# A change to a kernel

A Trainium2 kernel in raw Bass. Each change is traced through the code before it is run; then its result is given, and at the end why.

## The inputs

From the reference program:

~~~python
kernel_name = 'mk_gnn_preln_d4_gnn_r8_08bdc2'
~~~

The reference program's inputs, by name, type and shape:

~~~text
x: float32 [12500, 128]
src: int32 [212500]
dst: int32 [212500]
edge_attr_16: float32 [212500, 16]
L0_gnn_W1: float32 [128, 128]
L0_gnn_a_src1: float32 [4, 32]
L0_gnn_a_dst1: float32 [4, 32]
L0_gnn_b1: float32 [128]
L0_gnn_W2: float32 [128, 128]
L0_gnn_a_src2: float32 [1, 128]
L0_gnn_a_dst2: float32 [1, 128]
L0_gnn_b2: float32 [128]
L1_gnn_eW1: float32 [272, 128]
L1_gnn_eb1: float32 [128]
L1_gnn_eW2: float32 [128, 128]
L1_gnn_eb2: float32 [128]
L1_gnn_nW1: float32 [256, 128]
L1_gnn_nb1: float32 [128]
L1_gnn_nW2: float32 [128, 128]
L1_gnn_nb2: float32 [128]
L2_gnn_W1: float32 [128, 128]
L2_gnn_b1: float32 [128]
L2_gnn_g1: float32 [128]
L2_gnn_be1: float32 [128]
L2_gnn_W2: float32 [128, 128]
L2_gnn_b2: float32 [128]
L2_gnn_g2: float32 [128]
L2_gnn_be2: float32 [128]
L2_gnn_Wf: float32 [128, 128]
L2_gnn_bf: float32 [128]
L3_gnn_gamma: float32 [128]
L3_gnn_beta: float32 [128]
L3_gnn_W_self: float32 [128, 128]
L3_gnn_W_neigh: float32 [128, 128]
L3_gnn_b: float32 [128]
~~~

## The kernel

This version passes the check below. Parts that the changes do not touch are left out, as marked.

~~~python
from contextlib import ExitStack
import concourse.bass as bass
from concourse import mybir
F32 = mybir.dt.float32
I32 = mybir.dt.int32
BF16 = mybir.dt.bfloat16
ALU = mybir.AluOpType
ACT = mybir.ActivationFunctionType
AX_X = mybir.AxisListType.X
P = 128
N = 12500
E = 212500
D = 128
NT = (N + P - 1) // P
NP = NT * P
WIN = NP + P
ROW = 1664
G = ROW // P
K = G * P
EP = K * P
LAST = E - (P - 1) * ROW
GRP = 7
GW = GRP * P
NG = NT // GRP
HALF = 8
EI = K // (2 * HALF)
BT = 32
NBT = K // BT
HEADS = 4
HID = 32
SLOPE = 0.2
BIG = 1e30
EPS = 1e-5
LEAD = 64
BW = 112
# ... lines 36 to 45 left out
        self.sem, self.at = sem, at
    def after(self, n):
        return n + self.at
    def passed(self, n):
        self.at += n
def build(nc, t, out, stop=99):
    ctx = ExitStack()
    with ctx:
        ctx.enter_context(nc.allow_non_contiguous_dma(reason="columns of one element a row, all short"))
        def sb(name, shape, dt=F32):
            return ctx.enter_context(nc.sbuf_tensor(name, shape, dt))
# ... lines 57 to 66 left out
        ald_e = dram("ald_e", (K * HEADS, P))
# ... lines 68 to 76 left out
        attr_d = dram("attr_d", (EP, 16))
# ... lines 78 to 88 left out
        F = sb("F", [P, WIN])
        srcT = sb("srcT", [P, K + BT], I32)
        locT = sb("locT", [P, K])
        ebi = sb("ebi", [1, K], I32)
        wk = sb("wk", [P, 6 * GW])
        wts = sb("wts", [P, 7 * P])
        ident = sb("ident", [P, P])
        iota_row = sb("iota_row", [P, P])
# ... lines 97 to 111 left out
        PS = ctx.enter_context(nc.psum_tensor("PS", [P, 8 * 512], F32))
        def bank(b, w=512):
            return PS[:, b * 512:b * 512 + w]
# ... lines 115 to 121 left out
        idx_ready = sig("idx_ready")
        onehot_ready = sig("onehot_ready")
        scaled = sig("scaled")
        summed = sig("summed")
        added = sig("added")
# ... lines 127 to 131 left out
        loads = sig("loads")
# ... lines 133 to 151 left out
        packed, turned, loc_rows, softmax_step, exped, w_turned, w_ready, ends_kept, pieces_kept, ald_in = (
# ... lines 153 to 155 left out
        idx_taken = sig("idx_taken")
        spread = sig("spread", 0)
        picked = sig("picked", 0)
        half_in = [sig(f"half_in{b}", 0) for b in range(2)]
# ... lines 160 to 187 left out
        with nc.Block() as block:
# ... lines 189 to 222 left out
            def _(v):
# ... lines 224 to 250 left out
                ends = same_ends[:, :].rearrange("p (g e) -> p g e", e=2)
# ... lines 252 to 300 left out
        rows = wk[:, 8 * P:8 * P + 2 * GRP * P].bitcast(I32)
        with nc.Block() as block:
# ... lines 303 to 349 left out
            def _(act):
# ... lines 351 to 360 left out
                act.activation(wk[0:NT, 4 * P:5 * P], wk[0:NT, 4 * P:5 * P], ACT.Sqrt).then_inc(act_a.sem, 1)
            @block.tensor
            def _(pe):
                pe.wait_ge(dve_c.sem, dve_c.after(1))
                pe.transpose(PS[0:NT, 0:P], cnt2, ident[:, :]).then_inc(pe_a.sem, 1)
                pe.wait_ge(dve_c.sem, dve_c.after(4))
                pe.transpose(PS[:, 1024:1024 + NT], wk[0:NT, 5 * P:6 * P], ident[0:NT, 0:NT])
                pe.transpose(PS[:, 2048:2048 + NT], wk[0:NT, 3 * P:4 * P], ident[0:NT, 0:NT]).then_inc(pe_a.sem, 1)
            @block.sync
            def _(sp):
                for a in range(2):
                    sp.wait_ge(dve_a.sem, dve_a.after((2 + 3 * a) * (GRP + 1)))
                    sp.dma_start(whole_rows[a][0:WIN, :].rearrange("(p i) d -> p (i d)", p=P).rearrange("p (m c) -> p m c", m=2),
                                 F[:, 0:WIN // 2].unsqueeze(1).broadcast_to([P, 2, WIN // 2])).then_inc(tables_zero.sem, 16)
                sp.wait_ge(dve_a.sem, dve_a.after(8 * (GRP + 1)))
                m = KT // FILL
                sp.dma_start(rec_d.rearrange("(p m j) w -> p m (j w)", p=P, m=m),
                             empty.unsqueeze(1).broadcast_to([P, m, FILL * RW])).then_inc(tables_zero.sem, 16)
                sp.wait_ge(dve_c.sem, dve_c.after(2))
                sp.dma_start(start_d[0:NP].rearrange("(i p) -> i p", p=P), wk[0:NT, P:2 * P]).then_inc(loads.sem, 16)
                sp.dma_start(flat(start_d[NP:NP + P]), wk[0:1, 0:P]).then_inc(loads.sem, 16)
                sp.wait_ge(loads.sem, loads.after(32))
                sp.dma_start(wk[0:NT, 2 * P:3 * P], start_d[1:NP + 1].rearrange("(i p) -> i p", p=P)).then_inc(loads2.sem, 16)
                sp.wait_ge(dve_c.sem, dve_c.after(4))
                sp.dma_start(dinv_d.rearrange("(i p) -> i p", p=P), wk[0:NT, 5 * P:6 * P]).then_inc(stores.sem, 16)
# ... lines 386 to 389 left out
            def _(pool):
                with pool.Fori(0, NG // 2) as i:
                    for b in range(2):
                        pool.wait_ge(idx_ready.sem, idx_ready.after(i * 2 + b + 1))
                        pool.wait_ge(dve_b.sem, dve_b.after(i * (2 * GRP)))
                        pool.sem_inc(idx_taken.sem, 1)
                        for j in range(GRP):
                            pool.indirect_dma_start(rows[:, (b * GRP + j) * P:(b * GRP + j + 1) * P], None, dst_d,
                                                    bass.IndirectOffsetOnAxis(idx[:, b * HALF + j:b * HALF + j + 1], 0))\
                                .then_inc(half_in[b].sem, 16)
# ... lines 400 to 404 left out
        def row_stats(v, src, q):
            for j in range(GRP):
                c = q * GRP + j
                v.bn_stats(st6[:, bass.ds(c * 6, 6)], src[:, bass.ds(c * D, D)]).then_inc(dve_s.sem, 1)
        def stats_of(v, src, q):
            for j in range(GRP):
                c = q * GRP + j
                v.bn_stats(st6[:, c * 6:c * 6 + 6], src[:, c * D:(c + 1) * D]).then_inc(dve_s.sem, 1)
# ... lines 413 to 431 left out
        def norm_on_act(act, src, dst, q, func, done):
            for c in range(q * GRP, (q + 1) * GRP):
                last = act.activation(dst[:, c * D:(c + 1) * D], src[:, c * D:(c + 1) * D], func,
                                      scale=rstd[:, c:c + 1], bias=nmr[:, c:c + 1])
            last.then_inc(done.sem, 1)
        def layer_norm(src, dst, have_stats=False, next_stats=False):
            on_dve = [] if next_stats else [q for q in range(NG) if q % 2]
            with nc.Block() as block:
                @block.vector
                def _(v):
# ... lines 442 to 445 left out
                    for n, q in enumerate(on_dve):
                        sg, dg = (group(a[:, q * GW:(q + 1) * GW]) for a in (src, dst))
                        m3, r3 = (a[:, q * GRP:(q + 1) * GRP].unsqueeze(2).broadcast_to([P, GRP, D]) for a in (mean, rstd))
                        v.tensor_tensor(dg, sg, m3, ALU.subtract).then_inc(dve_c.sem, 1)
# ... lines 450 to 475 left out
        def tile_of(buf, j, w=P):
            return buf[:, j * w:(j + 1) * w]
# ... lines 478 to 480 left out
        def project(weight, table, from_f=False, bias=None, scale=False, init_f=False, al=None, heads=0,
# ... lines 482 to 484 left out
            with nc.Block() as block:
# ... lines 486 to 530 left out
                def _(act):
                    for q in range(NG):
# ... lines 533 to 536 left out
                        if not from_f:
                            act.copy(hT[b], psT).then_inc(act_a.sem, 1)
                        else:
                            act.activation(hT[b], grp(F, q), **act_f).then_inc(act_a.sem, 1)
                @block.vector
                def _(v):
                    def self_terms(q):
                        v.wait_ge(pe_c.sem, pe_c.after(q + 1))
                        v.tensor_copy(grp(F, q), psI).then_inc(dve_c.sem, 1)
                    for q in range(NG):
# ... lines 547 to 558 left out
                        if al is not None:
                            c = 3072 + b * 512
                            both = PS[:, c:c + GRP * 2 * heads].rearrange("p (i h) -> p i h", h=2 * heads)
                            cols = slice(q * GRP * heads, (q + 1) * GRP * heads)
# ... lines 563 to 570 left out
                def _(sp):
                    for q in range(NG):
                        sp.wait_ge(dve_a.sem, dve_a.after(q + 1))
                        sp.dma_start(rows_of(table, q), group(ost[q % 2])).then_inc(half_out[q % 2].sem, 16)
# ... lines 575 to 597 left out
        QUAD = 4
        gbuf = [wk[:, j * P:(j + 1) * P] for j in range(2 * HALF)]
        onehot = [wk[:, (2 * HALF + j) * P:(2 * HALF + j + 1) * P] for j in range(2 * HALF)]
        iota_ps = PS[:, 7 * 512:7 * 512 + P]
        in_tiles_of = lambda a: a.rearrange("p (j c) -> p j c", c=P)
        def onehots_of(v, k0, dst, w=P, loc=None):
            loc = locT[:, k0:k0 + HALF] if loc is None else loc
            return v.tensor_tensor(dst, iota_ps[:, 0:w].unsqueeze(1).broadcast_to([P, HALF, w]),
                                   loc.unsqueeze(2).broadcast_to([P, HALF, w]), ALU.is_equal)
        def first_nodes(k0):
            return nc.values_load_multi_w_load_instructions(
                ebi[0:1, k0:k0 + HALF], engines=[mybir.EngineType.DVE], min_val=0, max_val=NP,
                skip_runtime_bounds_check_because="dst holds node numbers")[1]
        def aggregate(table, loading=()):
            NH, NBK = K // HALF, 6
            with nc.Block() as block:
                @block.sync
                def _(sp):
                    for dst, src in loading:
                        sp.dma_start(dst, src).then_inc(loads.sem, 16)
# ... lines 618 to 620 left out
                def _(pool):
                    for h in range(NH):
                        if h >= 2:
                            pool.wait_ge(summed.sem, summed.after(2 * h - 2))
                        for j in range(HALF):
                            k = h * HALF + j
                            pool.indirect_dma_start(gbuf[k % (2 * HALF)], None, table, bass.IndirectOffsetOnAxis(srcT[:, k:k + 1], 0))\
                                .then_inc(gathered[k // QUAD % 4].sem, 16)
                @block.tensor
                def _(pe):
                    for g in range(K // QUAD):
                        pe.wait_ge(gathered[g % 4].sem, gathered[g % 4].after((g // 4 + 1) * 16 * QUAD))
                        if g % 2 == 0:
                            pe.wait_ge(onehot_ready.sem, onehot_ready.after(g // 2 + 1))
                        if g >= NBK:
                            pe.wait_ge(added.sem, added.after((g - NBK + 1) * QUAD))
                        for u in range(QUAD):
                            j = (g * QUAD + u) % (2 * HALF)
                            last = pe.matmul(tile_of(bank(g % NBK), u), gbuf[j], onehot[j], start=True, stop=True)
                        last.then_inc(summed.sem, 1)
                @block.vector
                def _(v):
                    def make(h):
                        if h >= 2:
                            v.wait_ge(summed.sem, summed.after(2 * h - 2))
                        at_h = (2 + h % 2) * HALF * P
                        onehots_of(v, h * HALF, in_tiles_of(wk[:, at_h:at_h + HALF * P])).then_inc(onehot_ready.sem, 1)
                    linker(v)(v.tensor_copy(iota_ps, iota_row[:, :]))
                    make(0)
                    make(1)
                    for h in range(NH):
                        first_dst = first_nodes(h * HALF)
                        for j in range(HALF):
                            k = h * HALF + j
                            cols = F[:, bass.ds(first_dst[j], P)]
                            if j % QUAD == 0:
                                v.wait_ge(summed.sem, summed.after(k // QUAD + 1))
                            if k > 0:
                                v.wait_ge(added.sem, added.after(k))
                            v.tensor_tensor(cols, cols, tile_of(bank(k // QUAD % NBK), k % QUAD), ALU.add).then_inc(added.sem, 1)
                        if h + 2 < NH:
                            make(h + 2)
            for s in gathered[0:4]:
                s.passed(16 * QUAD * (K // QUAD // 4))
            summed.passed(K // QUAD)
            added.passed(K)
            onehot_ready.passed(NH)
            loads.passed(16 * len(loading))
        def attention(heads, table, ald_table, ex, whole_rows):
            R = heads * BT
            TW = D + heads
            raw = hs[:, 0:ROW * heads]
            held = [F[:, h * ROW:(h + 1) * ROW] for h in range(heads)]
            same = hs[:, ROW * HEADS:ROW * (HEADS + 1)]
            alh = wk[:, 0:heads]
            first_dst = wk[:, P:P + 1].bitcast(I32)
            gt = [hs[:, s * BT * TW:(s + 1) * BT * TW].rearrange("p (j f) -> p j f", f=TW) for s in range(2)]
            kept = hs[:, NP - 2 * K:]
            used = [2 * HALF * P]
            def in_wk(width):
# ... lines 681 to 692 stand in the diff
                    pool.wait_ge(loads.sem, loads.after(32))
                    pool.sem_inc(idx_taken.sem, 1)
                    pool.indirect_dma_start(alh, None, ald_table,
                                            bass.IndirectOffsetOnAxis(first_dst, 0)).then_inc(picked.sem, 16)
                @block.sync
                def _(sp):
                    sp.dma_start(same, same_d).then_inc(loads.sem, 16)
                    sp.dma_start(first_dst, dst_d.rearrange("(p g) c -> p (g c)", p=P)[:, 0:1]).then_inc(loads.sem, 16)
                    sp.dma_start(raw, ex.rearrange("(p j) h -> p (j h)", p=P)).then_inc(ald_in.sem, 16)
                    rows = ald_e[0:K * heads, :].rearrange("(g u h j) c -> u h j g c", u=P // BT, h=heads, j=BT)
                    for h in range(heads):
                        sp.wait_ge(dve_a.sem, dve_a.after(h + 1))
                        for u in range(P // BT):
                            sp.dma_start(rows[u, h], held[h][u * BT:(u + 1) * BT, :].rearrange("j (g c) -> j g c", c=P))\
                                .then_inc(stores.sem, 16)
                    sp.wait_ge(stores.sem, stores.after(16 * heads * (P // BT)))
                @block.vector
                def _(v):
                    v.wait_ge(picked.sem, picked.after(16))
                    v.wait_ge(ald_in.sem, ald_in.after(16))
                    for h in range(heads):
                        ad = raw.rearrange("p (j h) -> p j h", h=heads)[:, :, h]
                        v.tensor_tensor_scan(held[h], same, ad, alh[:, h:h + 1], ALU.mult, ALU.add).then_inc(dve_a.sem, 1)
            loads.passed(32)
            picked.passed(16)
            ald_in.passed(16)
            dve_a.passed(heads)
# ... lines 720 to 912 stand in the diff
            used = [0]
            sq = in_wk(heads * NBT)
            pieces, runs, sums = in_wk(heads * WD), in_wk(heads * WD), in_wk(heads * WD)
            t1, cut, cut_next, carry, crow = (in_wk(w) for w in (WD, WD, WD, 4 * HEADS, 3 * P))
            crow = crow[0:HEADS, :]
            zh = [pieces[:, h * WD:(h + 1) * WD] for h in range(heads)]
            runh = [runs[:, h * WD:(h + 1) * WD] for h in range(heads)]
            in_tiles = lambda a: a.rearrange("p (h g e) -> p h g e", g=G, e=2)
            alone = same_ends[:, :].rearrange("p (g e) -> p g e", e=2)[:, :, 1]
            spread_c = in_wk(2 * K)
            coef = spread_c.rearrange("p (g e c) -> p g e c", e=2, c=P)
            run = spread_c
            weighed, keep_b = hs[:, 0:2 * K], hs[:, 2 * K:4 * K]
            piece_rows = weighed.rearrange("p (m f) -> p m f", f=D)
            whole = [hs[:, 2 * K + b * GW:2 * K + (b + 1) * GW] for b in range(2)]
            with nc.Block() as block:
                @block.sync
                def _(sp):
                    sp.dma_start(keep_b, row(keep_d).broadcast_to([P, 2 * K])).then_inc(loads.sem, 16)
                    for u in range(P // BT):
                        for h in range(heads):
                            sp.dma_start(sq[u * BT:(u + 1) * BT, h * NBT:(h + 1) * NBT].rearrange("j (g w) -> j g w", w=4),
                                         ends[h * BT:(h + 1) * BT, :].rearrange("j (g u w) -> j g u w", u=P // BT, w=4)[:, :, u])\
                                .then_inc(loads.sem, 16)
                    sp.wait_ge(loads.sem, loads.after(16 * (1 + heads * (P // BT))))
                @block.vector
                def _(v):
                    link = linker(v)
                    link(v.tensor_scalar(cut, same_ends[:, :], -1.0, BIG, ALU.add, ALU.mult))
                    link(v.tensor_copy(cut_next[:, 0:WD - 1], cut[:, 1:]))
                    link(v.tensor_scalar(cut_next[:, WD - 1:WD], link_next[:, :], -1.0, BIG, ALU.add, ALU.mult))
                    v.wait_ge(loads.sem, loads.after(16 * (1 + heads * (P // BT))))
                    for h in range(heads):
                        of_w = sq[:, h * NBT:(h + 1) * NBT].rearrange("p (g w e) -> p g w e", w=2, e=2)
                        v.tensor_copy(in_tiles(pieces)[:, h], of_w[:, :, 0])
                        link(v.tensor_copy(in_tiles(sums)[:, h], of_w[:, :, 1]))
                        link(v.tensor_scalar(t1[:, 0:G], alone, -1.0, -1.0, ALU.mult, ALU.subtract))
                        link(v.tensor_tensor(in_tiles(sums)[:, h, :, 1], in_tiles(sums)[:, h, :, 1], t1[:, 0:G], ALU.mult))
            loads.passed(16 * (1 + heads * (P // BT)))
            def carries(v, link, whole, backward, keep_op, keep, none):
                link(v.tensor_copy(carry[:, HEADS:HEADS + heads], whole.broadcast_to([P, heads])))
                v.nop().then_inc(dve_b.sem, 1)
                v.wait_ge(pe_b.sem, pe_b.after(keep["n"] + 1))
                link(v.memset(crow[0:heads, :], none))
                if keep_op == ALU.mult:
                    link(v.tensor_copy(crow[0:heads, 0:P], PS[0:heads, 512:512 + P]))
                else:
                    link(v.tensor_scalar(crow[0:heads, 0:P], PS[0:heads, 512:512 + P], -1.0, BIG, ALU.add, ALU.mult))
                op1 = ALU.add if keep_op == ALU.mult else ALU.max
                if backward:
                    link(v.tensor_tensor_scan(crow[0:heads, P:2 * P][:, ::-1], crow[0:heads, 0:P][:, ::-1],
                                              PS[0:heads, 0:P][:, ::-1], none, keep_op, op1))
                    into = crow[0:heads, P + 1:2 * P + 1]
                else:
                    link(v.tensor_tensor_scan(crow[0:heads, P + 1:2 * P + 1], crow[0:heads, 0:P], PS[0:heads, 0:P],
# ... lines 968 to 972 left out
                link(v.tensor_copy(carry[:, 0:heads], PS[:, 1024:1024 + heads]))
# ... lines 974 to 1018 left out
            with nc.Block() as block:
                @block.scalar
                def _(act):
                    act.activation(pieces, pieces, ACT.Exp).then_inc(act_a.sem, 1)
# ... lines 1023 to 1028 left out
            with nc.Block() as block:
                @block.tensor
                def _(pe):
                    pe.wait_ge(dve_b.sem, dve_b.after(1))
                    for n in range(2 * G):
                        if n >= 8:
                            pe.wait_ge(dve_c.sem, dve_c.after(n - 7))
                        pe.transpose(bank(n % 8, P), coef[:, n // 2, n % 2], ident[:, :]).then_inc(pe_a.sem, 1)
                    pe.wait_ge(dve_b.sem, dve_b.after(2))
                    for n in range(2 * G):
                        pe.wait_ge(dve_c.sem, dve_c.after(2 * G + n - 7))
                        pe.transpose(bank(n % 8, P), run[:, n * P:(n + 1) * P], ident[:, :]).then_inc(pe_a.sem, 1)
                @block.vector
                def _(v):
# ... lines 1043 to 1048 left out
                    for n in range(2 * G):
                        g, e = n // 2, n % 2
                        v.wait_ge(pe_a.sem, pe_a.after(n + 1))
                        v.tensor_tensor(weighed.rearrange("p (t n) -> p t n", n=2 * G)[:, :, n],
                                        kept[:, e * K + g * P:e * K + (g + 1) * P], bank(n % 8, P), ALU.mult).then_inc(dve_c.sem, 1)
# ... lines 1054 to 1057 left out
                    for n in range(2 * G):
                        v.wait_ge(pe_a.sem, pe_a.after(2 * G + n + 1))
                        v.tensor_copy(piece_rows[:, n], bank(n % 8, P)).then_inc(dve_c.sem, 1)
                @block.gpsimd
                def _(pool):
# ... lines 1063 to 1067 left out
                    pool.sem_inc(idx_taken.sem, 1)
# ... lines 1069 to 1072 left out
            with nc.Block() as block:
# ... lines 1074 to 1091 left out
                def _(v):
                    with v.Fori(0, NG // 2) as i:
                        for b in range(2):
                            q = i * 2 + b
                            cols = F[:, bass.ds(q * GW, GW)]
                            v.wait_ge(pe_a.sem, pe_a.after(q + 1))
                            v.tensor_tensor(cols, cols, psA[b], ALU.add).then_inc(dve_a.sem, 1)
# ... lines 1099 to 1102 left out
        def load_weights(items, rows=()):
            with nc.Block() as block:
                @block.sync
                def _(sp):
                    for dst, s in items:
                        sp.dma_start(dst, s).then_inc(loads.sem, 16)
                    sp.wait_ge(loads.sem, loads.after(16 * len(items)))
            loads.passed(16 * len(items))
        def attention_columns(w_sb, wt_sb, a_sb, al_sb, heads):
            with nc.Block() as block:
                @block.tensor
                def _(pe):
                    pe.transpose(bank(0, P), w_sb, ident[:, :]).then_inc(pe_a.sem, 1)
                    pe.wait_ge(dve_a.sem, dve_a.after(1))
                    pe.matmul(bank(1, 2 * heads), wt_sb, a_sb, start=True, stop=True).then_inc(pe_a.sem, 1)
                @block.vector
                def _(v):
                    v.wait_ge(pe_a.sem, pe_a.after(1))
                    v.tensor_copy(wt_sb, bank(0, P)).then_inc(dve_a.sem, 1)
# ... lines 1122 to 1170 left out
        with nc.Block() as block:
# ... lines 1172 to 1178 left out
            def _(pe):
                pe.wait_ge(dve_a.sem, dve_a.after(1))
                pe.matmul(bank(7, NB), ones, tally, start=True, stop=True).then_inc(pe_a.sem, 1)
# ... lines 1182 to 1226 left out
        with nc.Block() as block:
            @block.sync
            def _(sp):
                per = P // HALF // 4
                with sp.Fori(0, G) as g:
                    with sp.Fori(0, per) as m:
                        for r in range(4):
                            sp.wait_ge(packed.sem, packed.after(((g * per + m) * 4 + r) * 2 + 1))
# ... lines 1235 to 1238 left out
            def _(act):
                with act.Fori(0, RB // 4) as i:
                    for r in range(4):
                        k0 = i * (4 * HALF) + r * HALF
# ... lines 1243 to 1246 left out
            def _(v):
# ... lines 1248 to 1251 left out
                with v.Fori(0, RB // 4) as i:
                    for r in range(4):
                        n = i * 4 + r
                        k0 = n * HALF
# ... lines 1256 to 1398 left out
        at_base = lambda n, eng: nc.values_load_multi_w_load_instructions(
            bases[0:1, bass.ds(n * RQ, RQ)], engines=[eng], min_val=0, max_val=NP,
            skip_runtime_bounds_check_because="the table holds first nodes of buckets")[1]
        with nc.Block() as block:
# ... lines 1403 to 1426 left out
            def steps(eng, step):
# ... lines 1428 to 1437 left out
            def _(v):
                def step(n, s, h):
                    if inside(n, -1):
                        d = (s - 1) % 2
                        v.wait_ge(pe_m.sem, pe_m.after(n))
                        v.wait_ge(pe_s.sem, pe_s.after(n - 2))
                        v.tensor_tensor(msg[d].rearrange("p (u f) -> p u f", f=P), bank(4 + d).rearrange("p (u f) -> p u f", f=P),
                                        every(bias_b[1], RQ), ALU.add).then_inc(z2_ready.sem, 1)
                    if inside(n, -2):
                        d = s % 2
                        first = at_base(n - 2, mybir.EngineType.DVE)
                        v.wait_ge(pe_s.sem, pe_s.after(n - 1))
                        for u in range(RQ):
                            cols = F[:, bass.ds(first[u], BW)]
                            v.wait_ge(added.sem, added.after((n - 2) * RQ + u))
                            v.tensor_tensor(cols, cols, PS[:, (6 + d) * 512 + u * BW:(6 + d) * 512 + (u + 1) * BW], ALU.add)\
                                .then_inc(added.sem, 1)
                    if inside(n, 2):
                        s2 = (s + 2) % 4
                        v.wait_ge(rec_in[s2].sem, rec_in[s2].after((round_of(n, h, s, 2) + 1) * 16))
                        v.wait_ge(pe_s.sem, pe_s.after(n - 1))
                        for u in range(RQ):
                            c = u * CW
                            last = v.tensor_scalar(comb[s2][:, c:c + BW], iota_row[:, 0:BW], comb[s2][:, c + P + 1:c + P + 2], None,
                                                   ALU.is_equal)
                        last.then_inc(onehot_ready.sem, 1)
                steps(v, step)
            @block.tensor
            def _(pe):
                def step(n, s, h):
                    d = s % 2
                    if inside(n, 0):
                        pe.wait_ge(turned_in.sem, turned_in.after(n + 1))
                        pe.wait_ge(win_in[s].sem, win_in[s].after((h + 1) * (16 * RQ)))
                        pe.wait_ge(got[s].sem, got[s].after((h + 1) * (16 * RQ)))
                        pe.wait_ge(h1_ready.sem, h1_ready.after(n - 1))
                        for u in range(RQ):
                            z = tile_of(bank(d), u)
                            pe.matmul(z, tile_of(b_rows[s], u), ident[:, :], is_transpose=True, start=True, stop=False)
                            last = pe.matmul(z, tile_of(a_win[s], u), tile_of(combT[d], u), start=False, stop=True)
                        last.then_inc(pe_z.sem, 1)
                    if inside(n, 1):
                        s1 = (s + 1) % 4
                        pe.wait_ge(onehot_ready.sem, onehot_ready.after(n + 2))
                        pe.wait_ge(rec_in[s1].sem, rec_in[s1].after((round_of(n, h, s, 1) + 1) * 16))
                        pe.wait_ge(turned_in.sem, turned_in.after(n))
                        for u in range(RQ):
                            last = pe.transpose(tile_of(bank(2 + s1 % 2), u), comb[s1][:, u * CW:u * CW + P], ident[:, :])
                        last.then_inc(pe_t.sem, 1)
                    if inside(n, -1):
                        d1 = (s - 1) % 2
                        pe.wait_ge(h1_ready.sem, h1_ready.after(n))
                        pe.wait_ge(z2_ready.sem, z2_ready.after(n - 2))
                        for u in range(RQ):
                            last = pe.matmul(tile_of(bank(4 + d1), u), tile_of(h1[d1], u), W[2], start=True, stop=True)
                        last.then_inc(pe_m.sem, 1)
                    if inside(n, -2):
                        s2 = (s - 2) % 4
                        pe.wait_ge(msg_ready.sem, msg_ready.after(n - 1))
                        pe.wait_ge(added.sem, added.after((n - 3) * RQ))
                        for u in range(RQ):
                            c = (6 + d) * 512 + u * BW
                            last = pe.matmul(PS[:, c:c + BW], tile_of(msg[d], u), comb[s2][:, u * CW:u * CW + BW],
                                             start=True, stop=True)
                        last.then_inc(pe_s.sem, 1)
                steps(pe, step)
            @block.scalar
            def _(act):
                def step(n, s, h):
                    if inside(n, 1):
                        d1 = (s + 1) % 2
                        act.wait_ge(pe_t.sem, pe_t.after(n + 2))
                        act.wait_ge(pe_z.sem, pe_z.after(n))
                        act.copy(combT[d1], bank(2 + d1)).then_inc(turned_in.sem, 1)
                    if inside(n, 0):
                        d = s % 2
                        act.wait_ge(pe_z.sem, pe_z.after(n + 1))
                        act.wait_ge(pe_m.sem, pe_m.after(n - 1))
                        act.activation(h1[d], bank(d), ACT.Silu).then_inc(h1_ready.sem, 1)
                    if inside(n, -1):
                        d = (s - 1) % 2
                        act.wait_ge(z2_ready.sem, z2_ready.after(n))
                        act.activation(msg[d], msg[d], ACT.Silu).then_inc(msg_ready.sem, 1)
# ... lines 1521 to 1796 left out
~~~

## The check

Each version is built for the chip and then run in the instruction-level simulator with its race detector on. The run must end, and the outputs must be finite and agree with the reference within bounds. A version can fail by a data race, a semaphore race, a deadlock, NaN or inf, wrong values, a read of memory that it has not written, or a refusal by the build. The simulator fills memory that was never written with NaN and refuses most reads of bytes that still belong to an earlier tile.

## Change 1, to the kernel above

~~~diff
--- before.py
+++ after.py
@@ -681,12 +681,11 @@
                 used[0] += width
                 return wk[:, used[0] - width:used[0]]
             onehot = [wk[:, j * P:(j + 1) * P] for j in range(2 * HALF)]
-            bidx = [in_wk(BT).bitcast(I32) for _ in range(2)]
             pack_al, pack_loc, loc_r, ald_r, z, t1, p_r, w_r, same_r = (in_wk(P) for _ in range(9))
             md, cut_r, w_c, ends = in_wk(2 * P), in_wk(P + 1), in_wk(P), in_wk(NBT * 4)
             m_r, d_r = md[:, 0:P], md[:, P:2 * P]
             heads_of = lambda a: a[:, 0:R].rearrange("p (h j) -> p h j", j=BT)
-            w_psum = lambda s: bank(6 + s if heads > 1 else 6, P)
+            w_psum = lambda s: bank(6 + s, P)
             with nc.Block() as block:
                 @block.gpsimd
                 def _(pool):
@@ -720,193 +719,169 @@
             stores.passed(16 * heads * (P // BT))
             MASKS, SUMMED_AL, LOGITS, MAX, SHIFTED, SUM, WEIGHTS, STEPS = 2, 3, 4, 6, 7, 9, 11, 11
             QH = BT // HALF
+            QB = BT // QUAD
+            RING = 3
             NATTR = 50
             ATTR = E // NATTR
+            iota_g = PS[:, 3 * 512:3 * 512 + P]
+            in_bank = lambda g: bank(g % RING)
             with nc.Block() as block:
                 @block.scalar
                 def _(act):
-                    act.copy(bidx[0], srcT[:, 0:BT]).then_inc(idx_ready.sem, 1)
-                    with act.Fori(0, NBT // 2) as i:
-                        for s in range(2):
-                            n = i * 2 + s
-                            act.wait_ge(half_in[1 - s].sem, half_in[1 - s].after((i + s) * (16 * BT)))
-                            act.copy(bidx[1 - s], srcT[:, bass.ds((n + 1) * BT, BT)]).then_inc(idx_ready.sem, 1)
+                    for n in range(NBT):
+                        s = n % 2
+                        if n > 0:
                             act.wait_ge(turned.sem, turned.after(n * 2))
-                            act.copy(heads_of(pack_loc), locT[:, bass.ds(n * BT, BT)].unsqueeze(1).broadcast_to([P, heads, BT]))\
-                                .then_inc(packed.sem, 1)
-                            act.wait_ge(turned.sem, turned.after(n * 2 + 1))
+                        act.copy(heads_of(pack_loc), locT[:, n * BT:(n + 1) * BT].unsqueeze(1).broadcast_to([P, heads, BT]))\
+                            .then_inc(packed.sem, 1)
+                        act.wait_ge(turned.sem, turned.after(n * 2 + 1))
+                        if n > 0:
                             act.wait_ge(softmax_step.sem, softmax_step.after((n - 1) * STEPS + MASKS))
-                            act.copy(loc_r[0:R, :], bank(4, P)[0:R, :]).then_inc(loc_rows.sem, 1)
-                            act.wait_ge(half_in[s].sem, half_in[s].after((i + 1) * (16 * BT)))
-                            act.copy(heads_of(pack_al), gt[s][:, :, D:].rearrange("p j h -> p h j")).then_inc(packed.sem, 1)
-                            act.wait_ge(softmax_step.sem, softmax_step.after(n * STEPS + SHIFTED))
-                            act.activation(p_r[0:R, :], p_r[0:R, :], ACT.Exp).then_inc(exped.sem, 1)
-                            act.wait_ge(softmax_step.sem, softmax_step.after(n * STEPS + SUM))
-                            act.copy(ends[0:R, bass.ds(n * 4, 4)].rearrange("p (w e) -> p w e", e=2),
-                                     md[0:R, :].rearrange("p (w c) -> p w c", c=P)[:, :, 0:P:P - 1]).then_inc(ends_kept.sem, 1)
-                            if heads == 1:
-                                act.wait_ge(w_turned.sem, w_turned.after(n + 1))
-                                act.copy(w_c[:, 0:R], bank(6, R)).then_inc(w_ready.sem, 1)
-                            for h in range(QH):
-                                q = n * QH + h
-                                act.wait_ge(summed.sem, summed.after(q + 1))
-                                act.copy(kept.rearrange("p (e k) -> p k e", e=2)[:, bass.ds(q * HALF, HALF), :],
-                                         PS[:, h % 2 * 1024:(h % 2 + 1) * 1024].rearrange("p (j c) -> p j c", c=P)[:, :, 0:P:P - 1])\
-                                    .then_inc(pieces_kept.sem, 1)
+                        act.copy(loc_r[0:R, :], bank(4, P)[0:R, :]).then_inc(loc_rows.sem, 1)
+                        act.wait_ge(half_in[s].sem, half_in[s].after((n // 2 + 1) * (16 * BT)))
+                        act.copy(heads_of(pack_al), gt[s][:, :, D:].rearrange("p j h -> p h j")).then_inc(packed.sem, 1)
+                        act.wait_ge(softmax_step.sem, softmax_step.after(n * STEPS + SHIFTED))
+                        act.activation(p_r[0:R, :], p_r[0:R, :], ACT.Exp).then_inc(exped.sem, 1)
+                        act.wait_ge(softmax_step.sem, softmax_step.after(n * STEPS + SUM))
+                        act.copy(ends[0:R, n * 4:n * 4 + 4].rearrange("p (w e) -> p w e", e=2),
+                                 md[0:R, :].rearrange("p (w c) -> p w c", c=P)[:, :, 0:P:P - 1]).then_inc(ends_kept.sem, 1)
+                        for g in range(n * QB, (n + 1) * QB):
+                            act.wait_ge(summed.sem, summed.after(g + 1))
+                            act.copy(kept.rearrange("p (e k) -> p k e", e=2)[:, g * QUAD:(g + 1) * QUAD, :],
+                                     in_bank(g).rearrange("p (j c) -> p j c", c=P)[:, :, 0:P:P - 1]).then_inc(pieces_kept.sem, 1)
                 @block.gpsimd
                 def _(pool):
-                    with pool.Fori(0, NBT // 2) as i:
-                        for s in range(2):
-                            n = i * 2 + s
-                            pool.wait_ge(idx_ready.sem, idx_ready.after(n + 1))
-                            for h in range(QH):
-                                pool.wait_ge(summed.sem, summed.after(n * QH + h - 2 * QH + 1))
-                                pool.sem_inc(idx_taken.sem, 1)
-                                for j in range(h * HALF, (h + 1) * HALF):
-                                    pool.indirect_dma_start(gt[s][:, j, :], None, table,
-                                                            bass.IndirectOffsetOnAxis(bidx[s][:, j:j + 1], 0))\
-                                        .then_inc(half_in[s].sem, 16)
+                    for n in range(NBT):
+                        for h in range(QH):
+                            if n >= 2:
+                                pool.wait_ge(summed.sem, summed.after((n - 2) * QB + 2 * h + 2))
+                            for j in range(h * HALF, (h + 1) * HALF):
+                                pool.indirect_dma_start(gt[n % 2][:, j, :], None, table,
+                                                        bass.IndirectOffsetOnAxis(srcT[:, n * BT + j:n * BT + j + 1], 0))\
+                                    .then_inc(half_in[n % 2].sem, 16)
                 @block.sync
                 def _(sp):
-                    def al_d(n):
-                        sp.wait_ge(softmax_step.sem, softmax_step.after((n - 1) * STEPS + SUMMED_AL))
-                        sp.dma_start(ald_r[0:R, :], ald_e[bass.ds(n * R, R), :]).then_inc(ald_in.sem, 16)
-                    def attributes(n):
-                        rows = bass.ds(n * ATTR, ATTR)
-                        sp.dma_start(attr_d[rows, :].rearrange("(a b) d -> a (b d)", a=10),
-                                     t["edge_attr_16"][rows, :].rearrange("(a b) d -> a (b d)", a=10)).then_inc(loads.sem, 16)
-                    if heads > 1:
-                        with sp.Fori(0, NATTR) as n:
-                            al_d(n)
-                            attributes(n)
-                        for n in range(NATTR, NBT):
-                            al_d(n)
-                    else:
-                        with sp.Fori(0, NBT) as n:
-                            al_d(n)
+                    for n in range(NBT):
+                        if n > 0:
+                            sp.wait_ge(softmax_step.sem, softmax_step.after((n - 1) * STEPS + SUMMED_AL))
+                        sp.dma_start(ald_r[0:R, :], ald_e[n * R:(n + 1) * R, :]).then_inc(ald_in.sem, 16)
+                        if heads > 1 and n < NATTR:
+                            rows = slice(n * ATTR, (n + 1) * ATTR)
+                            sp.dma_start(attr_d[rows, :].rearrange("(a b) d -> a (b d)", a=10),
+                                         t["edge_attr_16"][rows, :].rearrange("(a b) d -> a (b d)", a=10)).then_inc(loads.sem, 16)
                     sp.wait_ge(ald_in.sem, ald_in.after(16 * NBT))
                     if heads > 1:
                         sp.wait_ge(loads.sem, loads.after(16 * NATTR))
                 @block.tensor
                 def _(pe):
-                    with pe.Fori(0, NBT // 2) as i:
-                        for s in range(2):
-                            n = i * 2 + s
-                            pe.wait_ge(packed.sem, packed.after(2 * n + 1))
+                    for n in range(NBT):
+                        s = n % 2
+                        pe.wait_ge(packed.sem, packed.after(2 * n + 1))
+                        if n > 0:
                             pe.wait_ge(loc_rows.sem, loc_rows.after(n))
-                            pe.transpose(bank(4, P)[0:R, :], pack_loc[:, 0:R], ident[:, :]).then_inc(turned.sem, 1)
-                            pe.wait_ge(packed.sem, packed.after(2 * n + 2))
+                        pe.transpose(bank(4, P)[0:R, :], pack_loc[:, 0:R], ident[:, :]).then_inc(turned.sem, 1)
+                        pe.wait_ge(packed.sem, packed.after(2 * n + 2))
+                        if n > 0:
                             pe.wait_ge(softmax_step.sem, softmax_step.after((n - 1) * STEPS + SUMMED_AL))
-                            pe.transpose(bank(5, P)[0:R, :], pack_al[:, 0:R], ident[:, :]).then_inc(turned.sem, 1)
-                            pe.wait_ge(softmax_step.sem, softmax_step.after(n * STEPS + WEIGHTS))
-                            if heads == 1:
-                                pe.wait_ge(w_ready.sem, w_ready.after(n))
-                            else:
-                                pe.wait_ge(scaled.sem, scaled.after((n - 1) * BT))
-                            pe.transpose(w_psum(s), w_r, ident[:, :]).then_inc(w_turned.sem, 1)
-                            for h in range(QH):
-                                b, q = h % 2, n * QH + h
-                                pe.wait_ge(added.sem, added.after((q - 1) * HALF))
-                                pe.wait_ge(pieces_kept.sem, pieces_kept.after(q - 1))
-                                for j in range(HALF):
-                                    if heads > 1:
-                                        pe.wait_ge(scaled.sem, scaled.after(q * HALF + j + 1))
-                                    pe.wait_ge(onehot_ready.sem, onehot_ready.after(q * HALF + j + 1))
-                                    last = pe.matmul(PS[:, (b * HALF + j) * P:(b * HALF + j + 1) * P],
-                                                     gt[s][:, h * HALF + j, 0:D], onehot[b * HALF + j], start=True, stop=True)
-                                last.then_inc(summed.sem, 1)
+                        pe.transpose(bank(5, P)[0:R, :], pack_al[:, 0:R], ident[:, :]).then_inc(turned.sem, 1)
+                        pe.wait_ge(softmax_step.sem, softmax_step.after(n * STEPS + WEIGHTS))
+                        if n > 0:
+                            pe.wait_ge(scaled.sem, scaled.after(n * QH - 1))
+                        pe.transpose(w_psum(s), w_r, ident[:, :]).then_inc(w_turned.sem, 1)
+                        for g in range(n * QB, (n + 1) * QB):
+                            if g >= RING:
+                                pe.wait_ge(added.sem, added.after((g - RING + 1) * QUAD))
+                                pe.wait_ge(pieces_kept.sem, pieces_kept.after(g - RING + 1))
+                            if g % 2 == 0:
+                                pe.wait_ge(onehot_ready.sem, onehot_ready.after(g // 2 + 1))
+                                pe.wait_ge(scaled.sem, scaled.after(g // 2 + 1))
+                            for u in range(QUAD):
+                                j = g % QB * QUAD + u
+                                last = pe.matmul(tile_of(in_bank(g), u), gt[s][:, j, 0:D], onehot[j % (2 * HALF)], start=True, stop=True)
+                            last.then_inc(summed.sem, 1)
                 @block.vector
                 def _(v):
                     v.memset(same_r[0:R, 0:1], 0.0)
                     v.memset(w_r, 0.0)
                     v.memset(cut_r[0:R, 0:1], -BIG)
                     v.memset(cut_r[0:R, P:P + 1], -BIG)
+                    v.tensor_copy(iota_g, iota_row[:, :])
                     linker(v)(v.memset(F[:, :], 0.0))
-                    with v.Fori(0, NBT // 2) as i:
-                        for s in range(2):
-                            n = i * 2 + s
-                            def onehots(h):
-                                v.wait_ge(summed.sem, summed.after(n * QH + h - 1))
-                                for j in range(h * HALF, (h + 1) * HALF):
-                                    w, op = (w_c[:, j:j + 1], ALU.mult) if heads == 1 else (None, ALU.bypass)
-                                    v.tensor_scalar(onehot[j % (2 * HALF)], iota_row[:, :], locT[:, bass.ds(n * BT + j, 1)], w,
-                                                    ALU.is_equal, op).then_inc(onehot_ready.sem, 1)
-                            def scale(h):
-                                for j in range(h * HALF, (h + 1) * HALF):
-                                    g3 = gt[s][:, j, 0:D].rearrange("p (h d) -> p h d", h=heads)
-                                    w3 = heads_of(w_psum(s))[:, :, j:j + 1].broadcast_to([P, heads, D // heads])
-                                    v.tensor_tensor(g3, g3, w3, ALU.mult).then_inc(scaled.sem, 1)
-                            def add(h):
-                                k0 = n * BT + h * HALF
-                                _, first_dst = nc.values_load_multi_w_load_instructions(
-                                    ebi[0:1, bass.ds(k0, HALF)], engines=[mybir.EngineType.DVE], min_val=0, max_val=NP,
-                                    skip_runtime_bounds_check_because="dst holds node numbers")
-                                v.wait_ge(pieces_kept.sem, pieces_kept.after(n * QH + h + 1))
-                                for j in range(HALF):
-                                    cols = F[:, bass.ds(first_dst[j] + 1, P - 2)]
-                                    v.wait_ge(added.sem, added.after(k0 + j))
-                                    c = (h % 2 * HALF + j) * P
-                                    v.tensor_tensor(cols, cols, PS[:, c + 1:c + P - 1], ALU.add).then_inc(added.sem, 1)
-                            steps = [0]
-                            def step(ins):
-                                steps[0] += 1
-                                ins.then_inc(softmax_step.sem, 1)
-                                v.wait_ge(softmax_step.sem, softmax_step.after(n * STEPS + steps[0]))
-                            v.wait_ge(loc_rows.sem, loc_rows.after(n + 1))
-                            step(v.tensor_tensor(same_r[0:R, 1:], loc_r[0:R, 1:], loc_r[0:R, :-1], ALU.is_equal))
-                            step(v.tensor_scalar(cut_r[0:R, 1:P], same_r[0:R, 1:], -1.0, BIG, ALU.add, ALU.mult))
-                            if heads > 1:
-                                onehots(0)
-                            v.wait_ge(turned.sem, turned.after(2 * n + 2))
-                            v.wait_ge(ald_in.sem, ald_in.after((n + 1) * 16))
-                            step(v.tensor_tensor(z[0:R, :], bank(5, P)[0:R, :], ald_r[0:R, :], ALU.add))
-                            step(v.scalar_tensor_tensor(z[0:R, :], z[0:R, :], SLOPE, z[0:R, :], ALU.mult, ALU.max))
-                            step(v.tensor_tensor_scan(t1[0:R, :], cut_r[0:R, 0:P], z[0:R, :], -BIG, ALU.add, ALU.max))
+                    for n in range(NBT):
+                        s = n % 2
+                        def onehots(h):
+                            q = n * QH + h
+                            if q >= 2:
+                                v.wait_ge(summed.sem, summed.after(2 * q - 2))
+                            loc = locT[:, q * HALF:(q + 1) * HALF]
+                            v.tensor_tensor(wk[:, q % 2 * HALF * P:(q % 2 + 1) * HALF * P].rearrange("p (j c) -> p j c", c=P),
+                                            iota_g.unsqueeze(1).broadcast_to([P, HALF, P]),
+                                            loc.unsqueeze(2).broadcast_to([P, HALF, P]), ALU.is_equal).then_inc(onehot_ready.sem, 1)
+                        def scale(h):
+                            g4 = gt[s][:, h * HALF:(h + 1) * HALF, 0:D].rearrange("p j (h d) -> p j h d", h=heads)
+                            w4 = w_psum(s)[:, 0:R].rearrange("p (h j) -> p j h", j=BT)[:, h * HALF:(h + 1) * HALF, :]
+                            v.tensor_tensor(g4, g4, w4.unsqueeze(3).broadcast_to([P, HALF, heads, D // heads]), ALU.mult)\
+                                .then_inc(scaled.sem, 1)
+                        def add(h):
+                            k0 = n * BT + h * HALF
+                            first_dst = first_nodes(k0)
+                            for j in range(HALF):
+                                k = k0 + j
+                                cols = F[:, bass.ds(first_dst[j] + 1, P - 2)]
+                                if j % QUAD == 0:
+                                    v.wait_ge(summed.sem, summed.after(k // QUAD + 1))
+                                if k > 0:
+                                    v.wait_ge(added.sem, added.after(k))
+                                c = k % QUAD * P
+                                v.tensor_tensor(cols, cols, in_bank(k // QUAD)[:, c + 1:c + P - 1], ALU.add).then_inc(added.sem, 1)
+                        steps = [0]
+                        def step(ins):
+                            steps[0] += 1
+                            ins.then_inc(softmax_step.sem, 1)
+                            v.wait_ge(softmax_step.sem, softmax_step.after(n * STEPS + steps[0]))
+                        v.wait_ge(loc_rows.sem, loc_rows.after(n + 1))
+                        step(v.tensor_tensor(same_r[0:R, 1:], loc_r[0:R, 1:], loc_r[0:R, :-1], ALU.is_equal))
+                        step(v.tensor_scalar(cut_r[0:R, 1:P], same_r[0:R, 1:], -1.0, BIG, ALU.add, ALU.mult))
+                        onehots(0)
+                        v.wait_ge(turned.sem, turned.after(2 * n + 2))
+                        v.wait_ge(ald_in.sem, ald_in.after((n + 1) * 16))
+                        step(v.tensor_tensor(z[0:R, :], bank(5, P)[0:R, :], ald_r[0:R, :], ALU.add))
+                        step(v.scalar_tensor_tensor(z[0:R, :], z[0:R, :], SLOPE, z[0:R, :], ALU.mult, ALU.max))
+                        step(v.tensor_tensor_scan(t1[0:R, :], cut_r[0:R, 0:P], z[0:R, :], -BIG, ALU.add, ALU.max))
+                        if n > 0:
                             v.wait_ge(ends_kept.sem, ends_kept.after(n))
-                            step(v.tensor_tensor_scan(m_r[0:R, ::-1], cut_r[0:R, 1:][:, ::-1], t1[0:R, ::-1], -BIG, ALU.add, ALU.max))
-                            step(v.tensor_tensor(p_r[0:R, :], z[0:R, :], m_r[0:R, :], ALU.subtract))
-                            if heads > 1:
-                                onehots(1)
-                            v.wait_ge(exped.sem, exped.after(n + 1))
-                            step(v.tensor_tensor_scan(t1[0:R, :], same_r[0:R, :], p_r[0:R, :], 0.0, ALU.mult, ALU.add))
-                            step(v.tensor_tensor_scan(d_r[0:R, ::-1], cut_r[0:R, 1:][:, ::-1], t1[0:R, ::-1], -BIG, ALU.add, ALU.max))
-                            step(v.reciprocal(t1[0:R, :], d_r[0:R, :]))
+                        step(v.tensor_tensor_scan(m_r[0:R, ::-1], cut_r[0:R, 1:][:, ::-1], t1[0:R, ::-1], -BIG, ALU.add, ALU.max))
+                        step(v.tensor_tensor(p_r[0:R, :], z[0:R, :], m_r[0:R, :], ALU.subtract))
+                        onehots(1)
+                        v.wait_ge(exped.sem, exped.after(n + 1))
+                        step(v.tensor_tensor_scan(t1[0:R, :], same_r[0:R, :], p_r[0:R, :], 0.0, ALU.mult, ALU.add))
+                        step(v.tensor_tensor_scan(d_r[0:R, ::-1], cut_r[0:R, 1:][:, ::-1], t1[0:R, ::-1], -BIG, ALU.add, ALU.max))
+                        step(v.reciprocal(t1[0:R, :], d_r[0:R, :]))
+                        if n > 0:
                             v.wait_ge(w_turned.sem, w_turned.after(n))
-                            step(v.tensor_tensor(w_r[0:R, :], p_r[0:R, :], t1[0:R, :], ALU.mult))
-                            if heads == 1:
-                                v.wait_ge(w_ready.sem, w_ready.after(n + 1))
-                            else:
-                                v.wait_ge(w_turned.sem, w_turned.after(n + 1))
-                            if heads > 1:
-                                scale(0)
-                                scale(1)
-                            else:
-                                onehots(0)
-                                onehots(1)
-                            for h in range(2, QH):
-                                add(h - 2)
-                                onehots(h)
-                                if heads > 1:
-                                    scale(h)
-                            add(QH - 2)
-                            add(QH - 1)
-            idx_ready.passed(NBT + 1)
+                        step(v.tensor_tensor(w_r[0:R, :], p_r[0:R, :], t1[0:R, :], ALU.mult))
+                        v.wait_ge(w_turned.sem, w_turned.after(n + 1))
+                        scale(0)
+                        scale(1)
+                        for h in range(2, QH):
+                            add(h - 2)
+                            onehots(h)
+                            scale(h)
+                        add(QH - 2)
+                        add(QH - 1)
             packed.passed(2 * NBT)
             turned.passed(2 * NBT)
             softmax_step.passed(STEPS * NBT)
             for one in (loc_rows, exped, ends_kept, w_turned):
                 one.passed(NBT)
-            if heads == 1:
-                w_ready.passed(NBT)
-            summed.passed(NBT * QH)
-            pieces_kept.passed(NBT * QH)
+            summed.passed(NBT * QB)
+            pieces_kept.passed(NBT * QB)
             ald_in.passed(16 * NBT)
             if heads > 1:
                 loads.passed(16 * NATTR)
-            onehot_ready.passed(K)
+            onehot_ready.passed(NBT * QH)
+            scaled.passed(NBT * QH)
             added.passed(K)
-            if heads > 1:
-                scaled.passed(K)
             for one in half_in:
                 one.passed(16 * BT * (NBT // 2))
             WD = 2 * G
~~~

### Trace

1. The diff, hunk by hunk.
- Hunk 1: `bidx` is removed, so the `wk` offsets shift down by 64 columns; `w_psum(s)` becomes bank 6+s for every `heads`.
- Hunk 2, constants: `QB` = 8, `RING` = 3, `iota_g` = bank 3, `in_bank(g)` = bank g % 3. With K = 1664: NBT = 52, QH = 4, 416 groups g.
- ScalarE: unrolled; `bidx` and `w_c` copies removed; `kept` copied per group g from `in_bank(g)` after `summed` g+1.
- GpSimd: indices read from `srcT`; `idx_ready` and `idx_taken` removed; new `summed` wait.
- Sync: unrolled, same DMAs.
- TensorE: 4 matmuls per group into `in_bank(g)`; waits on `added`, `pieces_kept`, `onehot_ready`, `scaled` recounted.
- VectorE: `iota_g` copy; `onehots` and `scale` become one instruction per h; in `add` the `pieces_kept` wait is replaced by a `summed` wait.
- `passed` counts updated.

2. Counts. `summed` and `pieces_kept`: one per g, 52·8 = 416 = `NBT * QB`. `onehot_ready` and `scaled`: four per n, 208 = `NBT * QH`. `added`: 32 per n, 1664 = K. `half_in[s]`: 26 tiles × 32 DMAs × 16 = `16 * BT * (NBT // 2)`. `idx_ready` and `w_ready` get no increments here and no `passed`. All totals match their constants.

3. Removed waits. With the `bidx` copies go the `half_in[1 - s]` wait on ScalarE and the `idx_ready` wait on GpSimd. The writer of `srcT` is in lines left out. `half_in[s]` is waited on for (n//2+1)·512 by ScalarE. Can DMAs of tile n+2 fill that count early? They need `summed` ≥ n·8+2, which needs `scaled`, `w_turned`, WEIGHTS, `turned` 2n+2 and `packed` 2n+2, the increment behind that very wait. The count cannot be met by the later tile.

4. Reuse of `gt[s]`. GpSimd waits `(n - 2) * QB + 2 * h + 2`. For n = 2, h = 0 that is 2: groups 0 and 1, rows j = 0..7 of `gt[0]`. For h = 3 it is 8, rows 24..31. For n = 51, h = 3 it is 400, the end of tile 49. The Trainium skill, "TensorE: Matmul & The Clock Gate", states that matmuls complete in program order, so the increment on `last` covers the group. `scale(h)` and the `pack_al` copy precede those matmuls through `scaled` and the chain of step 3. The gathers overwrite only consumed rows.

5. One-hots. `onehots(h)` writes half q % 2 of `wk[:, 0:2048]`; matmul j reads `onehot[j % 16]`, half (j//8) % 2 = h % 2 = q % 2 as QH is even. The wait `2 * q - 2` covers groups up to 2q−3, the two groups of q−2: q = 2 waits for 2, q = 207 for 412. TensorE waits `g // 2 + 1` on `onehot_ready` and `scaled`: g = 0 needs 1, g = 414 needs 208. `iota_g` is written as float32 into PSUM before the linked `memset(F)`; the body of `linker` is left out, and the waited `step` instructions also stand before `onehots(0)`. `onehots` and `scale` each take one PSUM input; `g4` and `w4` have three free dims. No matmul targets bank 3 in this block.

6. Weights bank. The transpose for tile n writes bank 6+s, last read by `scale(3)` of tile n−2, increment number (n−1)·4. The wait `scaled.after(n * QH - 1)` = 4n−1 exceeds 4n−4, which closes the overwrite. The other bank is being read at most by `scale(3)` of n−1. With `heads` = 1, R = 32 and `w4` reads columns 0..31, all written by the full transpose.

7. Writes into the ring. Group g overwrites the bank of g−3. TensorE waits `added` ≥ (g−2)·4, all four adds of group g−3, and `pieces_kept` ≥ g−2, its copy. For g = 3: 4 and 1; g = 200: 792 and 198; g = 415: 1652 and 413. Four `start=True` matmuls share a bank in disjoint columns with no accumulation. TensorE is ordered against both readers.

8. Deadlock? VectorE after `scale(0)`, `scale(1)` has released groups 0..3. `add(0)` needs `summed` 1 and 2, available. Group 3 needs `added` 4 and `pieces_kept` 1; ScalarE reaches its copies after SUM, already passed. `onehots(2)` needs `summed` 2. `add(1)` needs 3 and 4. Next tile: `onehots(0)` needs 8n−2, met once `add(3)` of n−1 has run. ScalarE finishes tile n−1 at `summed` 8n, independent of tile n. No cycle forms.

9. The two readers of the ring. ScalarE: `act.wait_ge(summed.sem, summed.after(g + 1))`, then `act.copy(..., in_bank(g)...[:, :, 0:P:P - 1])`, columns 0 and 127 of each tile, all 128 partitions. VectorE: `v.wait_ge(summed.sem, summed.after(k // QUAD + 1))`, then `v.tensor_tensor(cols, cols, in_bank(k // QUAD)[:, c + 1:c + P - 1], ALU.add)`, columns 1..126 of the same bank. Does anything order the two? The old line `v.wait_ge(pieces_kept.sem, pieces_kept.after(n * QH + h + 1))` held the adds until the copy was complete; it is deleted. ScalarE never waits on `added`.

10. By hand, n = 0, g = 0: `summed` reaches 1. ScalarE is parked on that value, after the `ends` copy. VectorE is parked on it in `add(0)`, k = 0. One increment releases both onto bank 0, all four quadrants. For g = 200 (bank 2) both wait on 201; for g = 415 (bank 1) both wait on 416. An indirect order would have to pass through TensorE: `summed` g+1 implies copies of earlier groups at most (TensorE waits for `pieces_kept` ≥ g−2, the copy of group g−3), never of g.

11. Is a read beside a read at disjoint columns harmless? The Trainium skill, "PSUM — Partial Sum Buffer", states that two different engines on one bank and quadrant at once raise a collision, a ScalarE read with a VectorE read included and at disjoint columns too, with wrong data for the readers; its rule is to guard by bank and quadrant, not by address. The pair in step 9 is exactly that case.

12. Remaining places. `kept` layout: slice g·4..g·4+4 of k matches tile u = k % 4. Banks 4 and 5 keep their waits; the `n > 0` guards drop only waits of value ≤ 0 (for `scaled`, −1). `first_nodes(k0)` loads the same eight values. For `heads` = 1 the weight moves from the one-hot to `gt`, the same product. Whether the unrolled size (1664 indirect DMAs, 208 register loads) troubles the builder is not shown; `aggregate` prints those same counts.

13. Weighing. Counts, values and progress close. The one open fault is the unordered ScalarE and VectorE access to `in_bank(g)`, unordered on every schedule and first met at g = 0 of the first `attention` call. A refusal by the build is not indicated by any printed line. The forecast is a PSUM bank conflict reported as a data race.

Verdict before the run: it fails with a data race (chance of passing: 17 in 100).

### Result

The version failed with a data race.

~~~text
PsumBankConflict: PSUM bank conflict (core 0): DVE READ(PS) and the earlier Activation READ(PS) both use PSUM bank 0, partitions 0-31, and nothing orders them: the earlier instruction is Activation instruction #188 and engine DVE is only synchronized with Activation instructions through #186.
Prior Instruction I-2342 : ACT TensorCopy wait:S[summed]>=65 out=[dt.float32@hs_set+9216:[[12544, 128], [1, 4], [1664, 2]]] in=[dt.float32@PS_set:[[4096, 128], [128, 4], [127, 2]]]  update:S[pieces_kept]++1
Current Instruction I-12516 : DVE TensorTensor out=[dt.float32@F_set:R[DVE_tmp_12521][[12672, 128], [1, 126]]] in=[dt.float32@F_set:R[DVE_tmp_12521][[12672, 128], [1, 126]], dt.float32@PS_set+1:[[4096, 128], [1, 126]]] op=AluOpType.add  update:S[added]++1
~~~

## Trying a fix

Steps 9 and 10 found this fault. Activation instruction #188 is the first copy (`kept` offset 0, group 0, bank 0); its wait, `summed` >= 65, likely means a base of 64. DVE knows Activation only through #186, the `Exp` copy's position. The adds need a per-group `pieces_kept` wait.

~~~diff
--- before.py
+++ after.py
@@ -831,4 +831,5 @@
                                 if j % QUAD == 0:
                                     v.wait_ge(summed.sem, summed.after(k // QUAD + 1))
+                                    v.wait_ge(pieces_kept.sem, pieces_kept.after(k // QUAD + 1))
                                 if k > 0:
                                     v.wait_ge(added.sem, added.after(k))
~~~

The added wait puts all four adds of a group behind that group's ScalarE copy, and TensorE still holds the next writer of the bank behind both. The new risk is a deadlock, but the copy needs only `summed` of its group and steps already passed; group 3 needs `added` 4 and `pieces_kept` 1, both reachable. Totals stay 416. A second fault, hidden behind group 0 or in left-out lines, is the remaining doubt. Chance of passing: 87 in 100.

The patched version passed the check.

The pass confirms that the `pieces_kept` wait closes the conflict and that no deadlock or second fault follows; the patched version was not run on a chip. The patch cures the fault. It gives up only the overlap of a group's adds with its own ScalarE copy, which could not stand. The `summed` wait beside it adds no order, since the copy waits for the same count. The `Exp` is an `act.activation`, not a "copy".

## Why change 1 failed

The Trainium skill, "PSUM — Partial Sum Buffer", gives the rule: two engines on one bank and quadrant collide, read against read and at disjoint columns too. Before the change, `v.wait_ge(pieces_kept.sem, pieces_kept.after(n * QH + h + 1))` in `add` kept the adds behind the copy. By the same page a chip is harmed when the reads overlap: status 1004 and wrong data for the readers (not run).

The trace in hindsight. The forecast was right. Steps 9 to 11 decided it and hold. The counts of step 12 hold on a recount: 1664 DMAs and K // HALF = 208 `first_nodes` calls stand both in `aggregate` and in the changed block. Step 5 rested on the left-out `linker`, and step 3 on the left-out writer of `srcT`. The build doubt of step 12 is settled, since the failing version built and ran; the patched version keeps those lines and passed the check whole.

To carry over. When a wait that orders two of TensorE, ScalarE and VectorE is removed or replaced, check whether both engines access the same PSUM bank and quadrant and whether something else still orders them. Disjoint columns and read-only access do not remove the need for an order between them.
